# A change to a kernel

A Trainium2 kernel in raw Bass. Each change is traced through the code before it is run; then its result is given, and at the end why.

## The inputs

From the reference program:

~~~python
kernel_name = 'mk_flamingo_gated_d4_seqx_r4_c4c661'
~~~

The reference program's inputs, by name, type and shape:

~~~text
x: float32 [8, 112, 256]
ctx_1024: float32 [8, 375, 256]
fside_BxSxS2_0: float32 [8, 112, 375]
mask_BxSxS2_ik1: int32 [8, 112, 375]
g_xattn: float32 [4]
g_ffn: float32 [4]
L0_xattn_ln1_g: float32 [256]
L0_xattn_ln1_b: float32 [256]
L0_xattn_ln2_g: float32 [256]
L0_xattn_ln2_b: float32 [256]
L0_xattn_Wq: float32 [256, 1024]
L0_xattn_Wkv: float32 [256, 2048]
L0_xattn_Wo: float32 [1024, 256]
L0_ffn_U1: float32 [256, 64]
L0_ffn_V1: float32 [64, 1024]
L0_ffn_b1: float32 [1024]
L0_ffn_U2: float32 [1024, 64]
L0_ffn_V2: float32 [64, 256]
L0_ffn_b2: float32 [256]
L1_xattn_Wq: float32 [256, 256]
L1_xattn_Wkv: float32 [256, 512]
L1_ffn_W_r: float32 [256, 256]
L1_ffn_W_k: float32 [256, 256]
L1_ffn_W_v: float32 [256, 256]
L1_ffn_mu_r: float32 [256]
L1_ffn_mu_k: float32 [256]
L2_xattn_wq_k: float32 [256, 256]
L2_xattn_wq_b: float32 [256]
L2_xattn_wk_k: float32 [256, 256]
L2_xattn_wk_b: float32 [256]
L2_xattn_wv_k: float32 [256, 256]
L2_xattn_wv_b: float32 [256]
L2_xattn_wo_k: float32 [256, 256]
L2_xattn_wo_b: float32 [256]
L2_ffn_wg: float32 [8, 256]
L2_ffn_w1: float32 [8, 1024, 256]
L2_ffn_w3: float32 [8, 1024, 256]
L2_ffn_w2: float32 [8, 256, 1024]
L3_xattn_Wq: float32 [256, 256]
L3_xattn_bq: float32 [256]
L3_xattn_Wk: float32 [256, 256]
L3_xattn_bk: float32 [256]
L3_xattn_Wv: float32 [256, 256]
L3_xattn_bv: float32 [256]
L3_xattn_Wo: float32 [256, 256]
L3_xattn_bo: float32 [256]
L3_ffn_ln1_g: float32 [256]
L3_ffn_ln1_b: float32 [256]
L3_ffn_w1: float32 [1024, 256]
L3_ffn_b1: float32 [1024]
L3_ffn_ln2_g: float32 [1024]
L3_ffn_ln2_b: float32 [1024]
L3_ffn_w2: float32 [256, 1024]
L3_ffn_b2: float32 [256]
~~~

## The kernel

This version passes the check below. Parts that the changes do not touch are left out, as marked.

~~~python
from contextlib import ExitStack
import concourse.bass as bass
from concourse import mybir
ALU = mybir.AluOpType
ACT = mybir.ActivationFunctionType
AX = mybir.AxisListType.X
F32 = mybir.dt.float32
F32R = mybir.dt.float32r
BF16 = mybir.dt.bfloat16
I32 = mybir.dt.int32
P = 128
B = 8
T = 112
S2 = 375
D = 256
DC = D // P
R = B * T
CR = S2 // 3
EPS = 1e-5
HALF = R // 2
# ... lines 21 to 26 left out
class Memory:
# ... lines 28 to 33 left out
    def sb(self, name, shape, dt=F32):
        size = 1
        for n in shape[1:]:
            size *= n
        words = size if dt != BF16 else size // 2
        view = self.arena[0:shape[0], self.at:self.at + words]
        self.at += words + words % 2
        assert self.at <= self.words, (self.phase, name, self.at)
        if dt != F32:
            view = view.bitcast(dt)
        if len(shape) > 2:
            names = "abcd"[:len(shape) - 1]
            view = view.rearrange(f"p ({' '.join(names)}) -> p {' '.join(names)}",
                                  **dict(zip(names, shape[1:])))
        return view
    def rounded(self, name, shape):
        return self.ctx.enter_context(self.nc.sbuf_tensor(f"{self.phase}_{name}", shape, F32R))
    def ps(self, name, banks=1):
# ... lines 52 to 68 left out
def broadcast_rows(ap, rows):
    return bass.AP(tensor=ap.tensor, offset=ap.offset, ap=[[0, rows], *[list(d) for d in ap.ap]])
# ... lines 71 to 98 left out
class Normalized:
    def __init__(self, m, st, out, banks, twice=False, affine=None, place=None):
# ... lines 101 to 104 left out
        self.xn = place if place is not None else m.sb("n_xn", [T, B, D])
# ... lines 106 to 162 left out
def narrow_attention(nc, st, phase, io, wq, wk, wv, wo, qb, kb, vb, ob, group=None, mask=None, gate=0, next_twice=False, spare=None):
    x, ident, tg, banks = st["x"], st["ident"], st["tanh_g"], st["banks"]
    headmask = st["headmask"]
    H, W, KEYS, PAD, NC = 16, 16, S2, 378, 3
# ... lines 167 to 175 left out
    first = [("K", 0, 0), ("Q", 0, 0), ("K", 1, 0), ("Q", 1, 0), ("V", 0, 0), ("V", 1, 0)]
    first_bank = [7, 6, 5, 4, 7, 6]
    later = {8: ("Q", 0, 1), 16: ("Q", 1, 1)}
    for b in range(B):
        if b + 1 < B:
            for k, kind, arg in ((2, "K", 0), (3, "K", 1), (6, "V", 0), (7, "V", 1)):
# ... lines 182 to 188 left out
    place = {p: j for j, p in enumerate(ordered)}
    LAST = max(later) + 1
    def moved(p):
        return tuple(1 + sum(q[0] in kinds for q in ordered[:place[p]]) for kinds in ("KVO", "I", "Q"))
    with ExitStack() as ctx:
# ... lines 194 to 202 left out
        xs, qm = m.sb("xs", [P, DC, R]), m.sb("qm", [P, DC, 2, R])
# ... lines 204 to 215 left out
        if grouped:
            gp = [m.sb(f"gp{u}", [T, KEYS]) for u in range(2)]
            mk = [m.sb(f"mk{u}", [T, KEYS], I32) for u in range(2)]
# ... lines 219 to 221 left out
        psT, psO, psP = [banks[:, 4 + j, :] for j in range(2)], banks[:, 6, :], banks[:, 7, :]
# ... lines 223 to 280 left out
        def _(pool):
# ... lines 282 to 292 left out
            def expand(gg):
# ... lines 294 to 297 left out
                pool.tensor_copy(invx[gg % 2].rearrange("t (h w) -> t h w", w=W),
                                 inv[:, u, 8 * g:8 * g + 8].unsqueeze(2).to_broadcast([T, 8, W])
# ... lines 300 to 341 left out
        def _(pe):
            def piece(p, bank):
# ... lines 344 to 346 left out
                if kind == "K":
# ... lines 348 to 387 left out
            def scores(n):
                b, i, s = n // STEPS, n // 2 % 4, n % 2
                u, g, e = b % 2, i // 2, i % 2
                if n % STEPS == 0:
                    pe.wait_ge(piece_moved, moved(("K", 1, b))[0])
# ... lines 393 to 402 left out
            def turn(n):
                for s in range(2):
# ... lines 405 to 413 left out
                    for c in range(NC):
                        mm = pe.transpose(psT[s][0:SZ, c * T:(c + 1) * T], prob[n % 4 * 2 + s][:, SZ * c:SZ * c + SZ],
# ... lines 416 to 438 left out
            for j, p in enumerate(first):
                if p == ("K", 0, 0):
# ... lines 441 to 467 left out
        def _(dve):
            def evacuate(p, bank):
# ... lines 470 to 472 left out
                dve.wait_ge(piece_ready, place[p] + 1)
# ... lines 474 to 476 left out
                if kind == "K":
# ... lines 478 to 482 left out
                elif kind == "V":
                    for i, ch in enumerate(((0, 1), (2,))[arg]):
                        flat = v[u][:, ch, :, :].rearrange("k h w -> k (h w)")
                        dims = [list(d) for d in flat.ap]
                        dst = bass.AP(tensor=flat.tensor, offset=flat.offset,
                                      ap=[dims[0], [64, 8], [48, 2], [1, W]])
                        op = dve.tensor_tensor(dst, ps[0:SZ, D * i:D * i + D].rearrange("k (h e w) -> k h e w", e=2, w=W),
                                               vbs[0:SZ, :].rearrange("k (h e w) -> k h e w", e=2, w=W), ALU.add)
# ... lines 491 to 504 left out
            def maximum(n):
# ... lines 506 to 517 left out
                else:
                    dve.tensor_reduce(negmax[:, r, :], banks[0:T, j:j + 2, 0:KEYS], AX, ALU.max,
                                      negate=True).then_inc(max_ready, 2)
            def copy_turned(n):
# ... lines 522 to 524 left out
                dve.tensor_copy(probT[n % 4 * 2 + 1].rearrange("k c t -> k (c t)"), psT[1][0:SZ, 0:NC * T]
# ... lines 526 to 540 left out
            dve.tensor_reduce(qmask, headmask[:].rearrange("p (a e) -> p e a", e=2), AX, ALU.add
# ... lines 542 to 571 left out
        def _(act):
            def high_context(b):
                u = b % 2
                act.wait_ge(raw_loaded[u], 16 * (b // 2) + 16)
                if b > 1:
                    act.wait_ge(piece_ready, place["V", 1, b - 2] + 1)
# ... lines 578 to 593 left out
            def copy_turned(n):
# ... lines 595 to 597 left out
                act.copy(probT[n % 4 * 2].rearrange("k c t -> k (c t)"), psT[0][0:SZ, 0:NC * T]
                         ).then_inc(copied0, 1)
            def odd(p, bank):
                kind, arg, f = p
                act.wait_ge(piece_ready, place[p] + 1)
# ... lines 603 to 611 left out
            def spread(gg):
                act.wait_ge(piece_ready, place["I", gg % 2, gg // 2] + 1)
# ... lines 614 to 619 left out
            for z in (z for slot in kvT for z in slot):
# ... lines 621 to 644 left out
def wide_attention(nc, st, phase, xT, io, wq, wk, wv, wo, latent_gb, ctx_gb, gate=0):
    x, ident, tg, headmask, banks = st["x"], st["ident"], st["tanh_g"], st["headmask"], st["banks"]
    H, KEYS, NC = 16, S2 + T, 4
# ... lines 648 to 654 left out
    first = [("C", 0, 0), ("C", 1, 0), ("K", 0, 0), ("Q", 0, 0), ("K", 1, 0), ("Q", 1, 0), ("K", 2, 0), ("Q", 2, 0),
             ("V", 0, 0), ("V", 1, 0), ("V", 2, 0)]
    steps = []
    for n in range(PAIRS + 4):
        b, k, g = n // STEPS, n % STEPS, n + AHEAD
        keys = [("K", g % STEPS, g // STEPS)] if g < PAIRS else []
# ... lines 661 to 671 left out
    place = {p: j for j, p in enumerate(ordered)}
    with ExitStack() as ctx:
        rounded_words = 6 * DC * INNER + 4 * DC * EVEN + 2 * KR * EVEN + 2 * MC * HALF + 2 * DC * R
# ... lines 675 to 679 left out
        xs = [m.rounded(f"x_{k}", [P, DC, R]) for k in ("high", "low")]
# ... lines 681 to 698 left out
        psT, psO = [banks[:, 2 + s, :] for s in range(2)], [banks[:, 4 + j, :] for j in range(2)]
# ... lines 700 to 718 left out
        def wait_moved(eng, p):
            kinds, sem = ("CV", act_moved) if p[0] in "CV" else ("KQO", dve_moved)
            eng.wait_ge(sem, sum(z[0] in kinds for z in ordered[:place[p] + 1]))
        def wait_piece(eng, p):
            eng.wait_ge(piece_ready, place[p] + 1)
# ... lines 724 to 805 left out
        def _(pe):
            def piece(p):
                kind, arg, b = p
                z, j = kvT[b % 2], place[p]
# ... lines 810 to 817 left out
                elif kind == "K":
# ... lines 819 to 842 left out
            def scores(n):
                b, k = n // STEPS, n % STEPS
                wait_moved(pe, ("K", k, b))
# ... lines 846 to 855 left out
            def turn(n):
                for s in range(2):
# ... lines 858 to 860 left out
                    for c in range(NC):
                        mm = pe.transpose(psT[s][0:SZ, c * T:(c + 1) * T], prob[n % PR][s][:, SZ * c:SZ * c + SZ],
# ... lines 863 to 909 left out
        def _(dve):
            highs = [0]
            def evacuate(p):
                kind, arg, b = p
                ps = banks[:, 6 + place[p] % 2, :]
                wait_piece(dve, p)
                if kind == "K":
# ... lines 917 to 954 left out
            def maximum(n):
                dve.wait_ge(s_ready, n + 1)
                dve.tensor_reduce(negmax[:, n % 4, :], banks[0:T, 0:2, 0:KEYS], AX, ALU.max,
# ... lines 958 to 1011 left out
        def _(act):
            def evacuate(p):
                kind, arg, b = p
                ps = banks[:, 6 + place[p] % 2, :]
# ... lines 1016 to 1038 left out
            def copy_turned(n):
                for s in range(2):
                    act.wait_ge(t_ready, 2 * n + s + 1)
                    act.copy(probT[n % 2][s].rearrange("k c t -> k (c t)"), psT[s][0:SZ, 0:NC * T]
# ... lines 1043 to 1046 left out
            for z in (z for slot in kvT for z in slot):
# ... lines 1048 to 1076 left out
def single_attention(nc, st, phase, io, wq, wk, wv, gate=1):
    x, ident, tg, banks = st["x"], st["ident"], st["tanh_g"], st["banks"]
    NC = 3
    SCALE = 1.0 / 16
    ctxT, ctx_rows = io["ctxT"], io["ctx"]
    with ExitStack() as ctx:
        m = Memory(nc, ctx, st, phase, words=ARENA)
        mix = m.sb("mix", [P, DC, D])
        xs, qs = (m.sb(n, [P, DC, R]) for n in ("xs", "qs"))
# ... lines 1086 to 1092 left out
        psS, psT, psU, psV = ([banks[:, 2 * n + u, :] for u in range(2)] for n in range(4))
# ... lines 1094 to 1125 left out
        def _(pe):
# ... lines 1127 to 1144 left out
            def turn(b):
# ... lines 1146 to 1148 left out
                for c in range(NC):
                    mm = pe.transpose(psT[b % 2][0:CR, c * T:(c + 1) * T], prob[b % 2][:, CR * c:CR * c + CR],
# ... lines 1151 to 1204 left out
        def _(dve):
            def maximum(b):
                dve.wait_ge(s_ready, b + 1)
                dve.tensor_reduce(negmax[:, b:b + 1], psS[b % 2][0:T, 0:S2], AX, ALU.max, negate=True
# ... lines 1209 to 1246 left out
        def _(act):
# ... lines 1248 to 1257 left out
            def move_turned(b):
# ... lines 1259 to 1261 left out
                act.copy(probT[b % 2].rearrange("k c t -> k (c t)"), psT[b % 2][0:CR, 0:NC * T]).then_inc(t_moved, 1)
# ... lines 1263 to 1390 left out
def shift_ffn(nc, st, xT, io, gate=5):
    x, tg = st["x"], st["tanh_g"]
    with ExitStack() as ctx:
# ... lines 1394 to 1397 left out
        mixed = [m.sb(f"mixed{j}", [P, DC, R]) for j in range(2)]
        relu = m.sb("relu", [P, 4, HALF])
        kT = m.sb("kT", [P, DC, R])
# ... lines 1401 to 1486 left out
                act.activation(r[:, b, :], psR[b % 4][0:T, 0:D], ACT.Sigmoid).then_inc(r_done, 1)
CAP = 30.0
class Assignment:
    def __init__(self, m, st, xT, wgT, ps, size, blocks, late, gate=6):
        self.wgT, self.xT, self.st, self.gate = wgT, xT, st, gate
        self.size, self.blocks, self.late = size, blocks, late
        self.spans = (R + size - 1) // size
        self.E = E = wgT.shape[1]
        scratch = xT[:].rearrange("p c r -> p (c r)")
        self.at = 0
        def place(*shape):
            words = 1
            for n in shape:
                words *= n
            view = scratch[0:T, self.at:self.at + words]
            self.at += words
            names = "abcd"[:len(shape)]
            if len(shape) > 1:
                view = view.rearrange(f"t ({' '.join(names)}) -> t {' '.join(names)}", **dict(zip(names, shape)))
            return view
        (self.capped, self.shifted, self.e, self.p, self.eq1, self.w1, self.p2, self.eq2, self.w2,
         self.base) = (place(B, E) for n in range(10))
        self.over, self.before_more, self.picked = place(E, self.spans - 1), place(E, E), place(2, B, E)
        self.reached, self.inside = place(2 * B, blocks + 1), place(2 * B, blocks)
        assert self.at <= scratch.shape[1]
        self.wg = m.sb("r_wg", [P, DC, E])
        self.one = m.sb("r_one", [T, 2, B, E])
        self.rev, self.before = m.sb("r_rev", [T, B, E]), m.sb("r_before", [T, E, E])
        self.row_at, self.starts = m.sb("r_row_at", [T, size]), m.sb("r_starts", [T, blocks + 2])
        self.e_at, self.t_at, self.b_at = m.sb("r_e_at", [T, E]), m.sb("r_t_at", [T, 1]), m.sb("r_b_at", [T, 2 * B])
        self.upper, self.ones = m.sb("r_upper", [T, T], BF16), m.sb("r_ones", [T, T], BF16)
        self.upper_f = m.sb("r_upper_f", [T, T])
        self.sel = m.sb("r_sel", [T, B + 1, E], BF16)
        self.top, self.itop, self.max, self.sum, self.inv = (m.sb(f"r_{n}", [T, B]) for n in (
            "top", "itop", "max", "sum", "inv"))
        self.best, self.first = m.sb("r_best", [T, 2, B]), m.sb("r_first", [T, 2, B])
        self.more, self.start, self.last = (m.sb(f"r_{n}", [T, E]) for n in ("more", "start", "last"))
        self.slot, self.block_of, self.row = (m.sb(f"r_{n}", [T, 2 * B]) for n in ("slot", "block_of", "row"))
        self.row_b = m.sb("r_row_b", [T, size], BF16)
# ... lines 1526 to 1540 stand in the diff
         self.s_token_made, self.s_slot_made, self.s_weighted, self.s_parts_made, self.s_weights_listed,
         self.s_slot_weighted) = (m.sem(f"r_{n}") for n in (
             "loaded", "consts", "l_ready", "capped_done", "shifted_done", "e_done", "step", "sel_made", "counted",
             "expert_made", "hot_made", "listed", "token_made", "slot_made", "weighted", "parts_made", "weights_listed",
             "slot_weighted"))
        self.hot = None
    def sync(self, sp):
        sp.dma_start(self.wg[:], self.wgT.rearrange("(c p) e -> p c e", p=P)).then_inc(self.s_loaded, 16)
    def gpsimd(self, pool):
        E, s = self.E, self.s_consts
        def numbers(out, pattern, base=0, by_partition=0):
            pool.iota(out, pattern, base=base, channel_multiplier=by_partition,
                      allow_small_or_imprecise_dtypes=True).then_inc(s, 1)
        numbers(self.rev, [[0, B], [-1, E]], base=E)
        numbers(self.before, [[1, E], [-1, E]])
        numbers(self.upper_f, [[1, T]], by_partition=-1)
        numbers(self.row_at, [[1, self.size]])
        numbers(self.starts, [[self.size, self.blocks + 2]])
        numbers(self.e_at, [[1, E]])
# ... lines 1560 to 1572 stand in the diff
            for k in range(DC):
                mm = pe.matmul(self.psL[:, b, :], self.xT[:, k, b * T:(b + 1) * T], self.wg[:, k, :],
                               start=(k == 0), stop=(k == DC - 1))
        mm.then_inc(self.s_l_ready, 1)
    def tensor_count(self, pe):
        E = self.E
        pe.wait_ge(self.s_consts, self.CONSTS)
        pe.wait_ge(self.s_sel_made, 1)
        flat = self.sel.rearrange("t b e -> t (b e)")
        pe.matmul(self.psC, self.upper, flat, start=True, stop=False)
        for b in range(B):
            n = B - b
            mm = pe.matmul(self.psC[:, (b + 1) * E:(B + 1) * E].rearrange("t (n e) -> t n e", e=E), self.ones,
# ... lines 1586 to 1597 stand in the diff
        for n in range(2 * B):
            mm = pe.matmul(self.psW, self.hot[:, n, 0:P], self.weights[:, n].rearrange("t j h -> t (j h)"),
                           start=(n == 0), stop=(n == 2 * B - 1))
        mm.then_inc(self.s_weights_listed, 1)
    def scalar(self, act):
        act.wait_ge(self.s_l_ready, 1)
        act.activation(self.capped, self.psL, ACT.Tanh, scale=1.0 / CAP).then_inc(self.s_capped_done, 1)
        act.wait_ge(self.s_shifted_done, 1)
        act.activation(self.e, self.shifted, ACT.Exp, scale=CAP).then_inc(self.s_e_done, 1)
    def vector(self, dve):
        E, K, step = self.E, self.blocks, self.s_step
        count = [0]
        def stepped(op):
            op.then_inc(step, 1)
            count[0] += 1
        def settle():
            dve.wait_ge(step, count[0])
        def wide(c):
            return c.unsqueeze(2).to_broadcast([T, B, E])
        dve.wait_ge(self.s_consts, self.CONSTS)
        dve.wait_ge(self.s_capped_done, 1)
        stepped(dve.tensor_reduce(self.max, self.capped, AX, ALU.max))
        settle()
        dve.tensor_tensor(self.shifted, self.capped, wide(self.max), ALU.subtract).then_inc(self.s_shifted_done, 1)
        dve.wait_ge(self.s_e_done, 1)
        stepped(dve.tensor_reduce(self.sum, self.e, AX, ALU.add))
        settle()
        stepped(dve.reciprocal(self.inv, self.sum))
        settle()
        stepped(dve.tensor_tensor(self.p, self.e, wide(self.inv), ALU.mult))
        for k, (p, eq, w) in enumerate(((self.p, self.eq1, self.w1), (self.p2, self.eq2, self.w2))):
            settle()
            stepped(dve.tensor_reduce(self.best[:, k, :], p, AX, ALU.max))
            settle()
            stepped(dve.tensor_tensor(eq, p, wide(self.best[:, k, :]), ALU.is_equal))
            settle()
            stepped(dve.tensor_tensor(w, eq, self.rev, ALU.mult))
            settle()
            stepped(dve.tensor_reduce(self.first[:, k, :], w, AX, ALU.max))
            settle()
            stepped(dve.tensor_tensor(self.one[:, k], w, wide(self.first[:, k, :]), ALU.is_equal))
            settle()
            if k == 0:
                stepped(dve.scalar_tensor_tensor(self.p2, self.one[:, 0], -2.0, self.p, ALU.mult, ALU.add))
        dve.tensor_tensor(self.sel[:, 0:B, :], self.one[:, 0], self.one[:, 1], ALU.add).then_inc(self.s_sel_made, 1)
        stepped(dve.tensor_tensor(self.top, self.best[:, 0, :], self.best[:, 1, :], ALU.add))
        settle()
        stepped(dve.reciprocal(self.itop, self.top))
        settle()
        stepped(dve.tensor_tensor(self.best, self.best, self.itop.unsqueeze(1).to_broadcast([T, 2, B]), ALU.mult))
        settle()
        dve.tensor_scalar(self.best, self.best, self.st["tanh_g"][0:T, self.gate:self.gate + 1], None, ALU.mult
                          ).then_inc(self.s_weighted, 1)
        dve.wait_ge(self.s_counted, 1)
        total = self.psC[:, B * E:(B + 1) * E]
        stepped(dve.tensor_tensor(self.over, total.unsqueeze(2).to_broadcast([T, E, self.spans - 1]),
                                  self.starts[:, 1:self.spans].unsqueeze(1).to_broadcast([T, E, self.spans - 1]), ALU.is_gt))
        settle()
        stepped(dve.tensor_reduce(self.more, self.over, AX, ALU.add))
        settle()
        stepped(dve.tensor_tensor(self.before_more, self.before, self.more.unsqueeze(1).to_broadcast([T, E, E]), ALU.mult))
        settle()
        stepped(dve.tensor_reduce(self.start, self.before_more, AX, ALU.add))
        settle()
        stepped(dve.tensor_tensor(self.start, self.start, self.e_at, ALU.add))
        settle()
        stepped(dve.tensor_tensor(self.last, self.start, self.more, ALU.add))
        stepped(dve.scalar_tensor_tensor(self.base, self.start.unsqueeze(1).to_broadcast([T, B, E]), float(self.size),
                                         self.psC[:, 0:B * E].rearrange("t (b e) -> t b e", e=E), ALU.mult, ALU.add))
        settle()
        stepped(dve.tensor_tensor(self.passed, self.last[0:1, 0:E - 1].unsqueeze(1).to_broadcast([1, K, E - 1]),
                                  self.row_at[0:1, 0:K].unsqueeze(2).to_broadcast([1, K, E - 1]), ALU.is_lt))
        stepped(dve.tensor_tensor(self.picked, self.one, self.base.unsqueeze(1).to_broadcast([T, 2, B, E]), ALU.mult))
        settle()
        stepped(dve.tensor_reduce(self.expert_f, self.passed, AX, ALU.add))
# ... lines 1673 to 1679 stand in the diff
        stepped(dve.tensor_tensor(self.inside, self.reached[:, :, 0:K], self.reached[:, :, 1:K + 1], ALU.subtract))
        stepped(dve.tensor_reduce(self.block_of, self.reached[:, :, 1:K], AX, ALU.add))
        settle()
        stepped(dve.scalar_tensor_tensor(self.row, self.block_of, -float(self.size), self.slot, ALU.mult, ALU.add))
# ... lines 1684 to 1695 stand in the diff
        dve.wait_ge(self.s_weighted, 1)
        for j in range(3):
            stepped(dve.tensor_copy(self.part[j], whole))
            settle()
            if j < 2:
                stepped(dve.tensor_tensor(self.remain[j], whole, self.part[j], ALU.subtract))
                whole = self.remain[j]
                settle()
            dve.tensor_tensor(self.weights[:, :, j, :], self.inside[:, :, K - self.late:K],
# ... lines 1705 to 1710 stand in the diff
    x, ident = st["x"], st["ident"]
    E, _, I = io["L2_ffn_w1T"].shape
    IC = I // P
    SIZE = P
    BLOCKS = (2 * R + E * SIZE - 1) // SIZE
    LATE = 2
    HI = I // 2
    QC = HI // P
    SLAB = DC * I
# ... lines 1720 to 1726 stand in the diff
        down_w = [m.sb(f"down{u}", [P, IC, D]) for u in range(DOWN)]
        xs = [[m.rounded(f"x{u}_{k}", [P, DC, SIZE]) for k in ("high", "low")] for u in range(2)]
        hs = [m.sb(f"h{u}", [P, IC, SIZE]) for u in range(2)]
        raw_place = m.sb("raw", [P, RING * PART])
        raw = [raw_place[:, j * PART:(j + 1) * PART] for j in range(RING)]
        gel_place = m.sb("gel", [P, 4 * HI])
        gel, gated = ([gel_place[:, (2 * n + j) * HI:(2 * n + j + 1) * HI] for j in range(2)] for n in range(2))
        zeros = m.sb("zeros", [P, D])
        rows_place = m.sb("rows", [P, B * D])
        rows, ys = ([rows_place[:, (2 * n + j) * D:(2 * n + j + 1) * D] for j in range(2)] for n in range(2))
        got = raw_place[0:T, 0:2 * B * D].rearrange("t (k b d) -> t k b d", k=2, b=B)
        xn = rows_place[0:T, :].rearrange("t (b d) -> t b d", b=B)
        ps1, ps3, psH = ([m.ps(f"{n}_{j}") for j in range(2)] for n in ("ps1", "ps3", "psH"))
        psX, psY = m.ps("psX"), m.ps("psY")
        spread = xT[:].rearrange("p c r -> p (c r)").rearrange("p (h r) -> p h r", h=LATE)
        back = ps1 + ps3
        norm = Normalized(m, st, xT, ps1 + ps3, place=xn)
        follow = Following(m, st)
        st["powered"] = 0
        routing = Assignment(m, st, xT, io["L2_ffn_wgT"], psY, SIZE, BLOCKS, LATE)
        routing.hot = gel_place[0:T, :].bitcast(BF16)[:, 0:2 * B * SIZE].rearrange("t (n s) -> t n s", n=2 * B)
        raw_loaded = [m.sem(f"raw_loaded{j}") for j in range(RING)]
        w_high, w_low_pool, w_low_dve = m.sem("w_high"), m.sem("w_low_pool"), m.sem("w_low_dve")
        rows_loaded, y_stored = ([m.sem(f"{n}{j}") for j in range(2)] for n in ("rows_loaded", "y_stored"))
        got_loaded = [m.sem(f"got_loaded{b}") for b in range(B)]
        x_stored, x_turned, x_high, x_low = (m.sem(n) for n in ("x_stored", "x_turned", "x_high", "x_low"))
        up_ready, gel_done, gated_done = m.sem("up_ready"), m.sem("gel_done"), m.sem("gated_done")
        h_turned, h_moved = m.sem("h_turned"), m.sem("h_moved")
        down_loaded = [m.sem(f"down_loaded{j}") for j in range(DOWN)]
        y_ready, y_moved, late_moved, added, finished = (m.sem(n) for n in (
            "y_ready", "y_moved", "late_moved", "added", "finished"))
        zeroed, zeros_stored, placed, spread_made, back_ready = (m.sem(n) for n in (
            "zeroed", "zeros_stored", "placed", "spread_made", "back_ready"))
        block = ctx.enter_context(nc.Block())
        def rounded_parts(k, i):
            return [w[:, i % 2, :, i // 2 * HI:(i // 2 + 1) * HI] for w in up_w[k % 2]]
        def raw_part(k, i):
            return raw[(4 * k + i) % RING].rearrange("p (c i) -> p c i", c=DC)
        def wait_low(eng, k, i):
            if k:
                eng.wait_ge(w_low_dve, 4 * (k - 1) + i + 1)
            else:
                eng.wait_ge(w_low_pool, i + 1)
        def low_weights(eng, k, i, parts=1):
            high, rest = rounded_parts(k, i)
            whole = raw_part(k, i)
            eng.wait_ge(w_high, 4 * k + i + 1)
            c = whole.shape[1] // parts
            for j in range(parts):
                part = slice(j * c, (j + 1) * c)
                op = eng.tensor_tensor(rest[:, part, :], whole[:, part, :], high[:, part, :].bitcast(F32), ALU.subtract)
            op.then_inc(w_low_dve if k else w_low_pool, 1)
        @block.sync
        def _(sp):
            def load_up(k, e):
                for i, z in enumerate(("L2_ffn_w1T", "L2_ffn_w3T") * 2):
                    n = 4 * k + i
                    if n >= RING:
                        wait_low(sp, (n - RING) // 4, (n - RING) % 4)
                    whole = io[z][bass.ds(e, 1)].rearrange("e (c p) i -> p (e c) i", p=P)
                    sp.dma_start(raw_part(k, i), whole[:, :, i // 2 * HI:(i // 2 + 1) * HI]
                                 ).then_inc(raw_loaded[n % RING], 16)
            def load_down(k, e):
                if k >= DOWN:
# ... lines 1791 to 1808 stand in the diff
            for k in range(1, BLOCKS):
                e = sp.value_load(routing.expert[0:1, k:k + 1], min_val=0, max_val=E - 1)
                load_up(k, e)
# ... lines 1812 to 1822 stand in the diff
                if k > 1:
                    pool.wait_ge(x_turned, k - 1)
# ... lines 1825 to 1830 stand in the diff
            for i in range(4):
                low_weights(pool, 0, i, 2)
            pool.wait_ge(x_stored, 16)
            pool.wait_ge(norm.turned, 2 * DC)
            pool.wait_ge(routing.s_token_made, 1)
            gather(0)
            gather(1)
            pool.wait_ge(routing.s_slot_weighted, 1)
# ... lines 1839 to 1855 stand in the diff
                pe.wait_ge(rows_loaded[k % 2], 16 * (k // 2 + 1))
                if k:
                    pe.wait_ge(x_low, k)
                for c in range(DC):
                    mm = pe.transpose(psX[:, c * P:(c + 1) * P], rows[k % 2][:, c * P:(c + 1) * P], ident[:])
                mm.then_inc(x_turned, 1)
            def up(k, j):
                n = 2 * k + j
                if j == 0:
                    pe.wait_ge(x_low, k + 1)
                if n > 1:
                    pe.wait_ge(gated_done, n - 1)
                for s, ps in enumerate((ps1, ps3)):
                    wait_low(pe, k, 2 * j + s)
                    for c in range(DC):
                        mm = split_product(pe, ps[n % 2], [z[:, c, :] for z in xs[k % 2]],
                                           [w[:, s, c, j * HI:(j + 1) * HI] for w in up_w[k % 2]],
                                           start=(c == 0), stop=(c == DC - 1))
                mm.then_inc(up_ready, 1)
            def turn_hidden(n):
                pe.wait_ge(gated_done, n + 1)
                if n > 1:
                    pe.wait_ge(h_moved, n - 1)
                for c in range(QC):
                    mm = pe.transpose(psH[n % 2][:, c * P:(c + 1) * P], gated[n % 2][:, c * P:(c + 1) * P], ident[:])
                mm.then_inc(h_turned, 1)
            def down(k):
                pe.wait_ge(h_moved, 2 * k + 2)
                pe.wait_ge(down_loaded[k % DOWN], 16 * (k // DOWN + 1))
                if k > BLOCKS - LATE:
                    pe.wait_ge(late_moved, k - (BLOCKS - LATE))
                elif k:
                    pe.wait_ge(y_moved, k)
                else:
                    pe.wait_ge(routing.s_slot_weighted, 1)
                for c in range(IC):
                    mm = pe.matmul(psY[:, 0:D], hs[k % 2][:, c, :], down_w[k % DOWN][:, c, :],
                                   start=(c == 0), stop=(c == IC - 1))
                mm.then_inc(y_ready, 1)
            norm.tensor(pe)
            norm.wait(pe)
            routing.tensor_logits(pe)
            routing.tensor_count(pe)
            routing.tensor_lists(pe)
            routing.tensor_weights(pe)
            turn(0)
            for k in range(BLOCKS):
                up(k, 0)
                if k:
                    turn_hidden(2 * k - 1)
                if k + 1 < BLOCKS:
                    turn(k + 1)
                up(k, 1)
                if k:
                    down(k - 1)
                turn_hidden(2 * k)
            turn_hidden(2 * BLOCKS - 1)
# ... lines 1913 to 1926 stand in the diff
                n = 4 * k + i
                act.wait_ge(raw_loaded[n % RING], 16 * (n // RING + 1))
                if k > 1:
                    act.wait_ge(up_ready, 2 * (k - 2) + i // 2 + 1)
                act.copy(rounded_parts(k, i)[0], raw_part(k, i)).then_inc(w_high, 1)
            def high_rows(k):
                act.wait_ge(x_turned, k + 1)
                if k > 1:
                    act.wait_ge(up_ready, 2 * (k - 1))
                act.copy(xs[k % 2][0][:].rearrange("p c s -> p (c s)"), psX[:, 0:D]).then_inc(x_high, 1)
            def gelu(n):
                act.wait_ge(up_ready, n + 1)
                if n > 1:
                    act.wait_ge(gated_done, n - 1)
                act.activation(gel[n % 2], ps1[n % 2], ACT.Gelu).then_inc(gel_done, 1)
            def move_hidden(n):
                k, j = n // 2, n % 2
                act.wait_ge(h_turned, n + 1)
                if k > 1 and j == 0:
                    act.wait_ge(y_ready, k - 1)
                act.copy(hs[k % 2][:, QC * j:QC * (j + 1), :].rearrange("p c s -> p (c s)"), psH[n % 2]
                         ).then_inc(h_moved, 1)
            def move_late(h):
                k = BLOCKS - LATE + h
                act.wait_ge(y_ready, k + 1)
                act.wait_ge(y_stored[k % 2], 16 * (k // 2))
                act.copy(ys[k % 2], psY[:, 0:D]).then_inc(late_moved, 1)
            split(0, 0)
            split(0, 1)
            split(0, 2)
            split(0, 3)
            routing.scalar(act)
            high_rows(0)
            for k in range(BLOCKS):
                more = k + 1 < BLOCKS
                gelu(2 * k)
                if k:
                    move_hidden(2 * k - 1)
                if more:
                    high_rows(k + 1)
                    split(k + 1, 0)
                    split(k + 1, 1)
                gelu(2 * k + 1)
                if more:
                    split(k + 1, 2)
                    split(k + 1, 3)
                else:
                    move_late(0)
                move_hidden(2 * k)
            move_hidden(2 * BLOCKS - 1)
            move_late(1)
        @block.vector
        def _(dve):
            def low_rows(k):
                dve.wait_ge(x_high, k + 1)
                high, rest = (z[:].rearrange("p c s -> p (c s)") for z in xs[k % 2])
                dve.tensor_tensor(rest, psX[:, 0:D], high.bitcast(F32), ALU.subtract).then_inc(x_low, 1)
            def gate(n):
                dve.wait_ge(gel_done, n + 1)
                if n > 1:
                    dve.wait_ge(h_turned, n - 1)
                dve.tensor_tensor(gated[n % 2], ps3[n % 2], gel[n % 2], ALU.mult).then_inc(gated_done, 1)
            def tokens():
                dve.wait_ge(placed, LATE)
                for h in range(LATE):
                    at = BLOCKS - LATE + h
                    dve.tensor_scalar(spread[:, h, :], spread[:, h, :], routing.token_f[:, 0, at:at + 1],
                                      routing.slot_weight[:, h:h + 1], ALU.is_equal, ALU.mult).then_inc(spread_made, 1)
            def move(k):
                dve.wait_ge(y_ready, k + 1)
                if k > 1:
# ... lines 1998 to 2004 stand in the diff
                    dve.scalar_tensor_tensor(x[:, b, :], got[:, k, b, :], routing.best[:, k, b:b + 1], x[:, b, :],
                                             ALU.mult, ALU.add).then_inc(added, 1)
            def returned(b):
                dve.wait_ge(back_ready, b // 2 + 1)
                dve.wait_ge(added, 2 * b + 2)
                dve.tensor_tensor(x[:, b, :], back[b // 2][0:T, D * (b % 2):D * (b % 2) + D], x[:, b, :], ALU.add
                                  ).then_inc(finished, 1)
            norm.vector_statistics(dve)
            norm.vector_output(dve)
            routing.vector(dve)
            low_rows(0)
            for k in range(BLOCKS):
                more = k + 1 < BLOCKS
                gate(2 * k)
                if k == 1:
                    tokens()
                if more:
                    low_rows(k + 1)
                    low_weights(dve, k + 1, 0)
                    low_weights(dve, k + 1, 1)
                gate(2 * k + 1)
                if more:
                    low_weights(dve, k + 1, 2)
                    if k:
                        move(k - 1)
                    low_weights(dve, k + 1, 3)
            dve.wait_ge(routing.s_weighted, 1)
            gathered(0)
            gathered(1)
            for b in range(B):
                if b + 2 < B:
                    gathered(b + 2)
                returned(b)
                if b:
                    dve.wait_ge(finished, b)
                    follow.row(dve, b - 1)
ROUND = 1.5 * 2.0 ** 23
class QuantizedWeights:
    QUARTERS = 4
# ... lines 2044 to 2079 left out
    def vector(self, dve, ps, tg):
        dve.tensor_reduce(self.total, ps[:, 0:4].rearrange("p (k h) -> p k h", h=2), AX, ALU.add).then_inc(self.step, 1)
# ... lines 2082 to 2107 left out
def quantized_ffn(nc, st, qw, out, gate=7):
# ... lines 2109 to 2112 left out
    with ExitStack() as ctx:
# ... lines 2114 to 2143 left out
        def _(pool):
            def diagonal(place, undo, b, undone, sem, busy):
# ... lines 2146 to 2148 left out
                pool.tensor_scalar(place[b % 2], ident[0:T, 0:T], undo[:, b:b + 1], None, ALU.mult).then_inc(sem, 1)
# ... lines 2150 to 2271 left out
        def _(dve):
            def rows(b):
# ... lines 2274 to 2282 left out
                dve.tensor_reduce(top1[:, one], hh, AX, ALU.max, apply_absolute_value=True).then_inc(h_step, 1)
# ... lines 2284 to 2301 left out
            def scaled(b):
# ... lines 2303 to 2307 left out
                dve.tensor_reduce(top2[:, one], zz, AX, ALU.max, apply_absolute_value=True).then_inc(z_step, 1)
# ... lines 2309 to 2337 left out
def flamingo_program(nc, io, out, layers=range(8)):
    with ExitStack() as ctx:
        def sb(name, shape):
            return ctx.enter_context(nc.sbuf_tensor(name, shape, F32))
        st = dict(x=sb("x", [T, B, D]), ident=sb("ident", [P, P]), tanh_g=sb("tanh_g", [P, 8]),
                  headmask=sb("headmask", [P, 8]),
                  banks=ctx.enter_context(nc.psum_tensor("banks", [P, 8, 512], F32)),
# ... lines 2345 to 2347 left out
        xT = sb("xT", [P, DC, R])
# ... lines 2349 to 2389 left out
def kernel(**inputs):
# ... lines 2391 to 2396 left out
    io = {name: nc.dram_tensor(f"in_{name}", a.shape, _mybir.dt.from_np(a.dtype), kind="ExternalInput").ap()
          for name, a in arrays.items()}
    out = nc.dram_tensor("out_x", (B, T, D), _mybir.dt.float32, kind="ExternalOutput").ap()
# ... lines 2400 to 2402 left out
~~~

## The check

Each version is built for the chip and then run in the instruction-level simulator with its race detector on. The run must end, and the outputs must be finite and agree with the reference within bounds. A version can fail by a data race, a semaphore race, a deadlock, NaN or inf, wrong values, a read of memory that it has not written, or a refusal by the build. The simulator fills memory that was never written with NaN and refuses most reads of bytes that still belong to an earlier tile.

## Change 1, to the kernel above

~~~diff
--- before.py
+++ after.py
@@ -1526,15 +1526,16 @@
         self.part = [m.sb(f"r_part{j}", [T, 2 * B], BF16) for j in range(3)]
         self.remain = [m.sb(f"r_remain{j}", [T, 2 * B]) for j in range(2)]
         self.weights, self.slot_weight = m.sb("r_weights", [T, 2 * B, 3, late], BF16), m.sb("r_slot_weight", [P, late])
-        self.slot_index = m.sb("r_slot_index", [T, 2 * B], I32)
         self.passed, self.expert_f = m.sb("r_passed", [1, blocks, E - 1]), m.sb("r_expert_f", [1, blocks])
         self.expert = m.sb("r_expert", [1, blocks], I32)
-        self.lists = m.sb("r_lists", [T, 2 * B, 2, blocks], BF16)
+        self.lists = m.sb("r_lists", [T, 2 * B, 3, blocks], BF16)
+        self.empty, self.place = m.sb("r_empty", [P, blocks]), m.sb("r_place", [P, blocks])
+        self.target = m.sb("r_target", [P, blocks], I32)
         self.token_f = m.sb("r_token_f", [P, size // P, blocks])
         self.token = m.sb("r_token", [P, size // P, blocks], I32)
         self.psL = ps[0:T, 0:B * E].rearrange("p (b e) -> p b e", e=E)
         self.psC = ps[0:T, B * E:2 * B * E + E]
-        self.psT = ps[:, 256:256 + size // P * 2 * blocks]
+        self.psT = ps[:, 256:256 + 3 * blocks]
         self.psW = ps[:, 384:384 + 3 * late]
         (self.s_loaded, self.s_consts, self.s_l_ready, self.s_capped_done, self.s_shifted_done, self.s_e_done,
          self.s_step, self.s_sel_made, self.s_counted, self.s_expert_made, self.s_hot_made, self.s_listed,
@@ -1560,13 +1561,14 @@
         numbers(self.t_at, [[0, 1]], base=1, by_partition=1)
         numbers(self.b_at, [[0, 2], [T, B]])
         pool.memset(self.ones, 1.0).then_inc(s, 1)
+        pool.memset(self.lists[:, 0:B, 2, :], 0.0).then_inc(s, 1)
         pool.memset(self.sel[:, B, :], 0.0).then_inc(s, 1)
         pool.wait_ge(s, 3)
         pool.tensor_scalar(self.before, self.before, 0.5, None, ALU.is_ge).then_inc(s, 1)
         pool.tensor_scalar(self.upper, self.upper_f, 0.5, None, ALU.is_ge).then_inc(s, 1)
         pool.wait_ge(s, 4)
         pool.tensor_copy(self.row_b, self.row_at).then_inc(s, 1)
-    CONSTS = 13
+    CONSTS = 14
     def tensor_logits(self, pe):
         pe.wait_ge(self.s_loaded, 16)
         for b in range(B):
@@ -1586,12 +1588,10 @@
                            self.sel[:, b, :].unsqueeze(1).to_broadcast([T, n, E]), start=False, stop=(b == B - 1))
         mm.then_inc(self.s_counted, 1)
     def tensor_lists(self, pe):
-        W = 2 * self.blocks
-        for h in range(self.size // P):
-            for n in range(2 * B):
-                pe.wait_ge(self.s_hot_made, n + 1)
-                mm = pe.matmul(self.psT[:, h * W:(h + 1) * W], self.hot[:, n, P * h:P * h + P],
-                               self.lists[:, n].rearrange("t s k -> t (s k)"), start=(n == 0), stop=(n == 2 * B - 1))
+        for n in range(2 * B):
+            pe.wait_ge(self.s_hot_made, n + 1)
+            mm = pe.matmul(self.psT, self.hot[:, n, 0:P], self.lists[:, n].rearrange("t s k -> t (s k)"),
+                           start=(n == 0), stop=(n == 2 * B - 1))
         mm.then_inc(self.s_listed, 1)
     def tensor_weights(self, pe):
         pe.wait_ge(self.s_parts_made, 3)
@@ -1673,7 +1673,6 @@
         stepped(dve.tensor_reduce(self.slot.rearrange("t (k b) -> t k b", k=2), self.picked, AX, ALU.add))
         settle()
         dve.tensor_copy(self.expert, self.expert_f).then_inc(self.s_expert_made, 1)
-        dve.tensor_copy(self.slot_index, self.slot).then_inc(self.s_slot_made, 1)
         stepped(dve.tensor_tensor(self.reached, self.slot.unsqueeze(2).to_broadcast([T, 2 * B, K + 1]),
                                   self.starts[:, 0:K + 1].unsqueeze(1).to_broadcast([T, 2 * B, K + 1]), ALU.is_ge))
         settle()
@@ -1684,12 +1683,13 @@
         stepped(dve.tensor_tensor(self.lists[:, :, 0, :], self.inside,
                                   self.b_at.unsqueeze(2).to_broadcast([T, 2 * B, K]), ALU.mult))
         stepped(dve.tensor_scalar(self.lists[:, :, 1, :], self.inside, self.t_at, None, ALU.mult))
+        stepped(dve.tensor_copy(self.lists[:, B:2 * B, 2, :], self.inside[:, B:2 * B, :]))
         settle()
         for n in range(2 * B):
             dve.tensor_scalar(self.hot[:, n, :], self.row_b, self.row[:, n:n + 1], None, ALU.is_equal
                               ).then_inc(self.s_hot_made, 1)
         dve.wait_ge(self.s_listed, 1)
-        stepped(dve.tensor_reduce(self.token_f, self.psT.rearrange("p (h s k) -> p h k s", s=2, k=K), AX, ALU.add))
+        stepped(dve.tensor_reduce(self.token_f, self.psT[:, 0:2 * K].rearrange("p (h s k) -> p h k s", s=2, k=K), AX, ALU.add))
         settle()
         dve.tensor_scalar(self.token, self.token_f, -1.0, 0.0, ALU.add, ALU.max).then_inc(self.s_token_made, 1)
         whole = self.best.rearrange("t k b -> t (k b)")
@@ -1705,6 +1705,12 @@
                               self.part[j].unsqueeze(2).to_broadcast([T, 2 * B, self.late]), ALU.mult
                               ).then_inc(self.s_parts_made, 1)
         dve.wait_ge(self.s_weights_listed, 1)
+        stepped(dve.tensor_scalar(self.empty, self.token_f[:, 0, :], 0.0, 2.0 * R + 1, ALU.is_equal, ALU.mult))
+        stepped(dve.scalar_tensor_tensor(self.place, self.psT[:, 2 * K:3 * K], float(R), self.token_f[:, 0, :],
+                                         ALU.mult, ALU.add))
+        settle()
+        dve.scalar_tensor_tensor(self.target, self.place, -1.0, self.empty, ALU.add, ALU.add
+                                 ).then_inc(self.s_slot_made, 1)
         dve.tensor_reduce(self.slot_weight, self.psW.rearrange("p (j h) -> p h j", j=3), AX, ALU.add
                           ).then_inc(self.s_slot_weighted, 1)
 def sparse_ffn(nc, st, xT, io):
@@ -1720,7 +1726,7 @@
     PART = SLAB // 2
     RING, DOWN = 12, 3
     rows_dram = nc.dram_tensor("f2_rows", (R, D), F32).ap()
-    y_dram = nc.dram_tensor("f2_y", (BLOCKS * SIZE, D), F32).ap()
+    y_dram = nc.dram_tensor("f2_y", (2 * R + 1, D), F32).ap()
     with ExitStack() as ctx:
         m = Memory(nc, ctx, st, "f2", words=ARENA - 8 * SLAB - 4 * DC * SIZE)
         up_w = [[m.rounded(f"up{u}_{k}", [P, 2, DC, I]) for k in ("high", "low")] for u in range(2)]
@@ -1791,18 +1797,11 @@
                     sp.wait_ge(y_ready, k - DOWN + 1)
                 sp.dma_start(down_w[k % DOWN][:], io["L2_ffn_w2T"][bass.ds(e, 1)].rearrange("e (c p) d -> p (e c) d", p=P)
                              ).then_inc(down_loaded[k % DOWN], 16)
-            def store(k):
-                sp.wait_ge(y_moved, k + 1)
-                sp.dma_start(y_dram[k * SIZE:(k + 1) * SIZE, :], ys[k % 2]).then_inc(y_stored[k % 2], 16)
             routing.sync(sp)
             load_up(0, 0)
             load_down(0, 0)
             sp.wait_ge(norm.xn_done, B)
             sp.dma_start(rows_dram.rearrange("(b t) d -> t b d", b=B), xn).then_inc(x_stored, 16)
-            sp.wait_ge(zeroed, 1)
-            sp.dma_start(y_dram[(BLOCKS - LATE) * SIZE:BLOCKS * SIZE, :].rearrange("(h p) d -> p h d", p=P),
-                         bass.AP(tensor=zeros.tensor, offset=zeros.offset,
-                                 ap=[list(zeros.ap[0]), [0, LATE], list(zeros.ap[1])])).then_inc(zeros_stored, 16)
             sp.wait_ge(routing.s_expert_made, 1)
             sp.wait_ge(rows_loaded[0], 16)
             last = None
@@ -1812,11 +1811,14 @@
                 if k > 1:
                     load_down(k - 1, last)
                 last = e
-                if 3 < k and k - 4 < BLOCKS - LATE:
-                    store(k - 4)
             load_down(BLOCKS - 1, last)
-            for k in range(BLOCKS - 4, BLOCKS - LATE):
-                store(k)
+            wait_low(sp, BLOCKS - 1, 3)
+            sp.wait_ge(zeros_stored, 16 * LATE)
+            for j in range(2):
+                sp.wait_ge(y_stored[j], 16 * ((BLOCKS - LATE + 1 - j) // 2))
+            for b in range(B):
+                sp.dma_start(got[:, :, b, :], y_dram[0:2 * R, :].rearrange("(k b t) d -> t k b d", k=2, b=B)[:, :, b, :]
+                             ).then_inc(got_loaded[b], 16)
         @block.gpsimd
         def _(pool):
             def gather(k):
@@ -1825,6 +1827,12 @@
                 pool.indirect_dma_start(rows[k % 2], None, rows_dram,
                                         bass.IndirectOffsetOnAxis(routing.token[:, 0, k:k + 1], 0)
                                         ).then_inc(rows_loaded[k % 2], 16)
+            def store(k):
+                pool.wait_ge(y_moved, k + 1)
+                if k:
+                    pool.wait_ge(y_stored[(k - 1) % 2], 16 * ((k - 1) // 2 + 1))
+                pool.indirect_dma_start(y_dram, bass.IndirectOffsetOnAxis(routing.target[:, k:k + 1], 0), ys[k % 2], None
+                                        ).then_inc(y_stored[k % 2], 16)
             norm.gpsimd_power(pool)
             routing.gpsimd(pool)
             pool.memset(zeros, 0.0).then_inc(zeroed, 1)
@@ -1839,17 +1847,20 @@
             for h in range(LATE):
                 pool.iota(spread[:, h, :], [[1, R]], base=1, channel_multiplier=0,
                           allow_small_or_imprecise_dtypes=True).then_inc(placed, 1)
+            pool.wait_ge(routing.s_slot_made, 1)
+            pool.wait_ge(zeroed, 1)
+            for h in range(LATE):
+                if h:
+                    pool.wait_ge(zeros_stored, 16 * h)
+                pool.indirect_dma_start(y_dram, bass.IndirectOffsetOnAxis(
+                    routing.target[:, BLOCKS - LATE + h:BLOCKS - LATE + h + 1], 0), zeros, None).then_inc(zeros_stored, 16)
+            pool.wait_ge(zeros_stored, 16 * LATE)
             for k in range(2, BLOCKS):
                 gather(k)
-            pool.wait_ge(zeros_stored, 16)
-            wait_low(pool, BLOCKS - 1, 3)
-            for j in range(2):
-                pool.wait_ge(y_stored[j], 16 * ((BLOCKS - LATE + 1 - j) // 2))
-            for b in range(B):
-                for k in range(2):
-                    pool.indirect_dma_start(got[:, k, b, :], None, y_dram,
-                                            bass.IndirectOffsetOnAxis(routing.slot_index[:, B * k + b:B * k + b + 1], 0)
-                                            ).then_inc(got_loaded[b], 16)
+                if k > 3:
+                    store(k - 4)
+            for k in range(BLOCKS - 4, BLOCKS - LATE):
+                store(k)
         @block.tensor
         def _(pe):
             def turn(k):
@@ -1913,14 +1924,14 @@
             down(BLOCKS - 1)
             pe.wait_ge(spread_made, LATE)
             pe.wait_ge(gated_done, 2 * BLOCKS)
-            for b in range(B):
-                for h in range(LATE):
-                    if b == 0:
-                        pe.wait_ge(late_moved, h + 1)
+            for h in range(LATE):
+                pe.wait_ge(late_moved, h + 1)
+                for b in range(B):
                     mm = pe.matmul(back[b // 2][0:T, D * (b % 2):D * (b % 2) + D], spread[:, h, b * T:(b + 1) * T],
-                                   ys[(BLOCKS - LATE + h) % 2], start=(h == 0), stop=(h == LATE - 1))
-                if b % 2:
-                    mm.then_inc(back_ready, 1)
+                                   ys[(BLOCKS - LATE + h) % 2], start=(h == 0 and b % 2 == 0),
+                                   stop=(h == LATE - 1 and b % 2 == 1))
+                    if h == LATE - 1 and b % 2:
+                        mm.then_inc(back_ready, 1)
         @block.scalar
         def _(act):
             def split(k, i):
@@ -1998,7 +2009,7 @@
                     dve.wait_ge(y_stored[k % 2], 16 * (k // 2))
                 dve.tensor_copy(ys[k % 2], psY[:, 0:D]).then_inc(y_moved, 1)
             def gathered(b):
-                dve.wait_ge(got_loaded[b], 32)
+                dve.wait_ge(got_loaded[b], 16)
                 for k in range(2):
                     if k:
                         dve.wait_ge(added, 2 * b + 1)
~~~

### Trace

1. The hunks in order:
- Assignment buffers: `slot_index` goes; `lists` gets a third plane; `empty`, `place`, `target` are new; `psT` becomes 3*blocks columns from 256.
- gpsimd: a memset of `lists[:, 0:B, 2, :]`; `CONSTS` 13 to 14.
- `tensor_lists`: one loop over n, output `psT`.
- vector: the `slot_index` copy goes; a copy fills plane 2; `token_f` reads `psT[:, 0:2 * K]`.
- vector tail: `empty`, `place`, `target`; `s_slot_made` moves here.
- `y_dram` has 2R+1 rows.
- sync: stores and zero fill go; `got` loads arrive.
- gpsimd: `store` as a scatter, two zero scatters, gathers of `got` removed.
- tensor tail: h becomes the outer loop, with new start and stop flags.
- vector `gathered`: 32 becomes 16.

2. Buffers. R = 896. E comes from an input, and the input list gives E = 8, so BLOCKS = 2815 // 128 = 21. `psT` then spans 256..318, below `psW` at 384. `lists` grows by 168 words, the three new tiles add about 66, and `slot_index` returns 16: under 1 KiB. ARENA is not printed, so no total can be formed.

3. Constants. Eight `numbers` calls, three memsets (`ones`, `lists`, `sel`), two `tensor_scalar` and one `tensor_copy` make 14, equal to `CONSTS`. The new memset comes after the iotas, so `wait_ge(s, 3)` still covers rev, before and upper_f, and `wait_ge(s, 4)` still covers `row_at`. DVE and PE both wait for 14, so planes 0..B-1 are zero before PE reads them. DVE writes only B..2B-1, disjoint.

4. Plane 2 values. `inside` is settled before `row`, hence before the new copy. The copy is stepped, and `settle()` precedes the `hot_made` loop, so PE sees it. Values 0 and 1 are exact in bf16; 7*112 = 784 = 49*16 is exact as well.

5. Index arithmetic. `b_at` is b*T and `t_at` is t+1, so `token_f` = b*112+t+1 for an occupied slot. `place` = k*896 + token_f and `target` = place - 1: row k*R + b*T + t, from 0 to 1791. For an empty slot every `inside` is 0, so token_f = 0, empty = 1793, target = 1792 = 2R. The tensor has 1793 rows, so this is in bounds. A real token cannot have token_f 0, because t+1 is at least 1.

6. Is `psT` still intact when read after `s_weights_listed`? `tensor_weights` opens with start=True in the same bank. The Trainium skill's PSUM page says such a start clears the bits over the bank, not the data. So columns 2K..3K keep their values. PE has finished in that bank at the increment, and its next write there, `down(0)`, waits for `s_slot_weighted`, issued later by DVE. The read is also settled through `step`. Only one tensor input is in PSUM, as VectorE requires. `empty` and `place` are both settled before `target`.

7. Does the later `s_slot_made` strand a waiter? Pool waits for it after `s_slot_weighted`, which DVE increments one instruction later. The new ops use none of the xT scratch that `pool.iota(spread...)` overwrites.

8. Scatters. Zero h=0, a wait at 16, zero h=1, a wait at 32, then the stores. store(0) has no prior store; store(1) waits y_stored[0] >= 16; store(10) waits y_stored[1] >= 80, five odd stores 1,3,5,7,9; store(18) waits y_stored[1] >= 144, nine odd stores 1..17. So scatters that both name row 1792 in different DMAs are ordered. Could duplicates of row 1792 inside one DMA matter? The skill's DMA page asks for unique indices within one DMA and says that of duplicates one lands; here nothing reads row 1792, since the load takes `y_dram[0:2 * R, :]`. Every row below 1792 has one slot, in a stored block or a late one, so all are written.

9. `ys` reuse. `move(2)` waits y_stored[0] >= 16, the completion of store(0). `move_late(0)`, k = 19, waits y_stored[1] >= 144; `move_late(1)` waits y_stored[0] >= 160, ten even stores. Both counts are reachable.

10. Deadlock on Pool. The order is gather(k), store(k-4). store(k-4) needs move(k-4), in DVE trip k-3, after down(k-4) in PE trip k-3. The gather held behind it, k+1, is needed by turn(k+1) in PE trip k, later. move(k), in DVE trip k+1, needs store(k-2), behind gather(k+2), which needs turn(k), done in PE trip k-1. At the end, stores 17 and 18 follow gather(20), and moves 17 and 18 occur in trips 18 and 19. No cycle.

11. SP tail. `wait_low(sp, BLOCKS - 1, 3)` means DVE has read the last raw part, and ACT before it through `w_high`; the k=0 Pool readers were waited for when the ring wrapped. So `got` may overwrite `raw_place`. SP waits zeros_stored 32, y_stored[0] 160 and y_stored[1] 144: all writes of `y_dram` have landed. Both sides of the load are [112, 2, 256], ordered (k b t), matching step 5. One DMA per b gives 16, matching `gathered`.

12. Tail matmuls. For h=0, b=0 starts and clears the bank; b=1 in the same bank has start False, finds clear bits and overwrites columns 256..511. At h=1 both add. A start at b=1 would have cleared b=0's bits; it is absent. The partitions are the same 0..111. The even half never gets stop=True; `psC`'s first E columns likewise never do, and the skill says the last-matmul flag has no observable effect on hardware. `back_ready` rises four times at h=1, once per completed bank, and `returned` waits b//2+1. `late_moved` is waited for at 1 and then 2 before each `ys` use.

13. Weighing. No changed line leaves an unordered access, a short count or a wrong index. The riskiest new access is the shared overflow row 2R, closed between DMAs by the zeros_stored waits and the y_stored wait in `store`, and left unread by the load's `0:2 * R`. The late `psT` read is closed by `s_weights_listed` and `s_slot_weighted`. What remains open is the arena total and how the race detector treats repeated rows within one scatter. The forecast is a pass.

Verdict before the run: it passes the check (chance of passing: 82 in 100).

### Result

The version passed the check.

## Why change 1 passed

A near version failed with a data race:

~~~text
RaceCondition: Single-core race (core 0)
READ(f2_arena) without proper synchronization with prior op WRITE(f2_arena) which is Pool instruction #386, but this READ is only synchronized with Pool instructions through #385. The current op is SDMA packets on SWDGE queue 0 (qPoolDynamic) engines 0,1,2,3,4,5,6,7,8,9,10,11,12,13,14,15 (#2 on engine 0).
Prior Instruction I-10714 :  PL Memset out=[dt.float32@f2_arena_set+22528:[[29592, 128], [1, 256]]] mode=Const constant=0  update:S[f2_zeroed]++1
[cut]
~~~

From that version to this one:

~~~diff
--- before.py
+++ after.py
@@ -1849,4 +1849,5 @@
                           allow_small_or_imprecise_dtypes=True).then_inc(placed, 1)
             pool.wait_ge(routing.s_slot_made, 1)
+            pool.wait_ge(zeroed, 1)
             for h in range(LATE):
                 if h:
@@ -1928,5 +1929,6 @@
                 for b in range(B):
                     mm = pe.matmul(back[b // 2][0:T, D * (b % 2):D * (b % 2) + D], spread[:, h, b * T:(b + 1) * T],
-                                   ys[(BLOCKS - LATE + h) % 2], start=(h == 0), stop=(h == LATE - 1))
+                                   ys[(BLOCKS - LATE + h) % 2], start=(h == 0 and b % 2 == 0),
+                                   stop=(h == LATE - 1 and b % 2 == 1))
                     if h == LATE - 1 and b % 2:
                         mm.then_inc(back_ready, 1)
~~~

The easiest break was the zero fill's move from the sync queue to Pool. The removed block held `sp.wait_ge(zeroed, 1)` ahead of its DMA out of `zeros`, so in the earlier kernel a semaphore ordered `pool.memset(zeros, 0.0).then_inc(zeroed, 1)` before that read. Here Pool both fills `zeros` and issues the scatters. The added `pool.wait_ge(zeroed, 1)` restores the order.

The near version lacks that line. Its message names the pair: the READ of SDMA packets on `qPoolDynamic` is synchronized only through Pool #385, while the memset that updates `S[f2_zeroed]` is #386. Being earlier on the same engine did not count as being complete. That rule rests on the message. The Trainium skill's GPSIMD page agrees for Pool instructions: completion gates what waits on the semaphore and does not hold back the next instruction.

The near version also used `start=(h == 0)` for every b with h outermost. By the skill's PSUM page, b=1's start would clear b=0's bits in their shared bank, so h=1 would overwrite b=0's sum. That is not run, since the race came first. This version starts only at even b.

On a chip. No chip run of this version is shown, and a pass in the simulator leaves that open.

The trace in hindsight. The forecast was right, but no step tested `zeroed` against the memset of `zeros`; step 8 lists the waits between scatters and omits it. Step 12 did close the other difference, the start flags.

Step 5, "For an empty slot every `inside` is 0", is false. In a partly filled block `inside` is 1 for that block's tokens; the slot is empty because `hot` is 0 at its row, so the products sum to 0 and target 1792 stands.

Step 7, "The new ops use none of the xT scratch", is false of the added plane copy: it reads `self.inside`, placed in that scratch, and is settled well before `s_slot_made`.

The block counts rest on E = 8, which the input list gives. The pass settles the arena space and, for the simulator, the repeated row 1792 within each of this kernel's scatters on these inputs, not repeated rows in general.

To carry over. When a DMA moves to the queue of the engine that fills its source, check that the wait on the fill's semaphore moves with it. When a matmul loop nest is swapped, check which start now clears a bank that another open group shares.
